# A change to a kernel

A Trainium2 kernel in raw Bass. Each change is traced through the code before it is run; then its result is given, and at the end why.

## The inputs

From the reference program:

~~~python
kernel_name = 'mk_dlrm_tower_d1_rec_r8_0fd68d'
~~~

The reference program's inputs, by name, type and shape:

~~~text
dense_ctx: float32 [512, 16]
ids: int32 [512, 32]
tbl_0: float32 [1000, 64]
tbl_1: float32 [1000, 64]
tbl_2: float32 [1000, 64]
tbl_3: float32 [12500, 64]
tbl_4: float32 [125000, 64]
tbl_5: float32 [12500, 64]
tbl_6: float32 [12500, 64]
tbl_7: float32 [1250, 64]
tbl_8: float32 [12500, 64]
tbl_9: float32 [12500, 64]
tbl_10: float32 [12500, 64]
tbl_11: float32 [12500, 64]
tbl_12: float32 [12500, 64]
tbl_13: float32 [12500, 64]
tbl_14: float32 [125000, 64]
tbl_15: float32 [1000, 64]
tbl_16: float32 [1000, 64]
tbl_17: float32 [12500, 64]
tbl_18: float32 [1250, 64]
tbl_19: float32 [12500, 64]
tbl_20: float32 [1250, 64]
tbl_21: float32 [12500, 64]
tbl_22: float32 [12500, 64]
tbl_23: float32 [1250, 64]
tbl_24: float32 [12500, 64]
tbl_25: float32 [1000, 64]
tbl_26: float32 [1000, 64]
tbl_27: float32 [1000, 64]
tbl_28: float32 [1000, 64]
tbl_29: float32 [1000, 64]
tbl_30: float32 [12500, 64]
tbl_31: float32 [12500, 64]
W_top1: float32 [512, 512]
b_top1: float32 [512]
W_top2: float32 [512, 256]
b_top2: float32 [256]
W_top3: float32 [256, 1]
L0_rec_kernel: float32 [64, 496, 64]
~~~

## The kernel

This version passes the check below.

~~~python
import concourse.bass as bass
from concourse import mybir
from contextlib import ExitStack
F32 = mybir.dt.float32
F32R = mybir.dt.float32r
I32 = mybir.dt.int32
MULT = mybir.AluOpType.mult
ADD = mybir.AluOpType.add
SUB = mybir.AluOpType.subtract
IS_EQUAL = mybir.AluOpType.is_equal
NOT_EQUAL = mybir.AluOpType.not_equal
COPY = mybir.ActivationFunctionType.Copy
RELU = mybir.ActivationFunctionType.Relu
P = 128
FEATURES, EMB, BATCH = 32, 64, 512
BTILES = BATCH // P
COUPLES = FEATURES // 2
TABLE_ROWS = (1000, 1000, 1000, 12500, 125000, 12500, 12500, 1250, 12500, 12500, 12500, 12500, 12500, 12500,
              125000, 1000, 1000, 12500, 1250, 12500, 1250, 12500, 12500, 1250, 12500, 1000, 1000, 1000, 1000,
              1000, 12500, 12500)
HOT_COUPLES = (0, 2, 3)
GATHERED = tuple(k for k in range(COUPLES) if k not in HOT_COUPLES)
HOT = 2 * len(HOT_COUPLES)
HOT_ROWS = 1000
HOT_CHUNKS = 8
HOT_PARTS = HOT_ROWS // HOT_CHUNKS
HOT_FEATURES = [n for n in range(FEATURES) if TABLE_ROWS[n] == HOT_ROWS][:HOT]
COLD_FEATURES = [n for n in range(FEATURES) if n not in HOT_FEATURES]
ORDER = [HOT_FEATURES[2 * HOT_COUPLES.index(k) + h] if k in HOT_COUPLES else
         COLD_FEATURES[2 * GATHERED.index(k) + h] for k in range(COUPLES) for h in range(2)]
TILES = [(j, m) for j in range(1, FEATURES) for m in range((j + 1) // 2)]
NTILES = len(TILES)
ROUND = 4
ROUNDS = NTILES // ROUND
CHUNK = 16
CHUNKS = NTILES // CHUNK
CHUNK_ROUNDS = CHUNK // ROUND
BLOCK_ROUNDS = P // (2 * ROUND)
BLOCKS = ROUNDS // BLOCK_ROUNDS
STRIP = 32
PAIRS = FEATURES * (FEATURES - 1) // 2
DENSE = 16
H1, H2 = 512, 256
H1T, H2T = H1 // P, H2 // P
X_SLOTS = 4
M_SLOTS = 3
HOT_SLOTS = 4
K_SLOTS = 3
PROD_SLOTS = 4
BIL_SLOTS = 3
def first_tile(couple):
    return couple * couple
def position(f):
    return 2 * HOT_COUPLES[f // 2] + f % 2
def couple_round(k):
    if k < 3:
        return 0
    slot_free = -(-first_tile(k - M_SLOTS + 1) // ROUND)
    ahead = (first_tile(k) - 12) // ROUND
    return max(slot_free, ahead, couple_round(k - 1) + 1)
def chunk_round(q):
    return max(0, CHUNK_ROUNDS * q - 5)
def high_round(q):
    return max(q > 1, chunk_round(q) - 3)
def z_row(tile, second):
    r = tile // ROUND
    return r // BLOCK_ROUNDS, STRIP * (tile % ROUND) + 2 * (r % BLOCK_ROUNDS) + second
def build(nc, ids, ids_hot, tables, kpairs, dense_rows, w1, b1, w2, b2, w3, out):
    couples_at, chunks_at, high_at = {}, {}, {}
    for k in range(COUPLES):
        couples_at.setdefault(couple_round(k), []).append(k)
    for q in range(CHUNKS):
        chunks_at.setdefault(chunk_round(q), []).append(q)
        high_at.setdefault(high_round(q), []).append(q)
    uses = []
    for r in range(ROUNDS):
        uses += [("hot", k) for k in couples_at.get(r, []) if k in HOT_COUPLES]
        uses += [("tiles", 2 * r), ("tiles", 2 * r + 1)]
    bil_slot = {use: n % BIL_SLOTS for n, use in enumerate(uses)}
    before = {use: uses[n - BIL_SLOTS] for n, use in enumerate(uses) if n >= BIL_SLOTS}
    ctx = ExitStack()
    with ctx:
        def sb(name, shape, dt=F32):
            return ctx.enter_context(nc.sbuf_tensor(name, shape, dt))
        def sem(name):
            return ctx.enter_context(nc.semaphore(name))
        ids_sb = sb("ids_sb", [P, BTILES, FEATURES], I32)
        x_rows = sb("x_rows", [P, X_SLOTS, BTILES, 2 * EMB])
        hot_row = sb("hot_row", [P, HOT_CHUNKS])
        hot_table = sb("hot_table", [P, 2, HOT_CHUNKS, 2, EMB], F32R)
        one_hot = sb("one_hot", [P, HOT_SLOTS, BATCH], F32R)
        ident = sb("ident", [P, P])
        x_t = sb("x_t", [P, COUPLES, BATCH])
        x_split = sb("x_split", [P, 2, 2, BATCH], F32R)
        moving = sb("moving", [P, M_SLOTS, 2, 2, BATCH], F32R)
        k_raw = sb("k_raw", [P, 2, CHUNK // 2 * P])
        k_split = sb("k_split", [P, 2, 2, CHUNK // 2 * P], F32R)
        k_st = sb("k_st", [P, K_SLOTS, CHUNK, P], F32R)
        prod = sb("prod", [P, PROD_SLOTS, 2, BATCH])
        pick = sb("pick", [P, 2 * STRIP - 2])
        late = sb("late", [P, 3, BLOCKS, BATCH])
        z_t = late[:, 0, :, :]
        dense_sb = late[:, 1, :, :]
        w1_sb = late[:, 2, :, :]
        b1_sb = sb("b1_sb", [P, H1T])
        w2_sb = sb("w2_sb", [P, H1T, H2])
        b2_sb = sb("b2_sb", [P, H2T])
        w3_sb = sb("w3_sb", [P, H2T])
        y_sb = sb("y_sb", [1, BATCH])
        early = late[:, :, :, :].rearrange("p a b n -> p (a b) n")
        hot_ids = early[:, 0:HOT, :].bitcast(I32)
        hot_raw = early[:, HOT:2 * HOT, :].rearrange("p f (c e) -> p f c e", e=EMB)
        h2_t = prod[:, 0, :, :]
        h1_t = prod[:, 1:3, :, :].rearrange("p a b n -> p (a b) n")
        bil = ctx.enter_context(nc.psum_tensor("bil", [P, BIL_SLOTS, 2, BATCH], F32))
        z_ps = ctx.enter_context(nc.psum_tensor("z_ps", [P, BATCH], F32))
        t_ps = ctx.enter_context(nc.psum_tensor("t_ps", [P, BATCH], F32))
        ids_in = sem("ids_in")
        weights_in = sem("weights_in")
        zeroed = sem("zeroed")
        pick_zeroed = sem("pick_zeroed")
        ident_ready = sem("ident_ready")
        pick_ready = sem("pick_ready")
        gathered = [sem(f"gathered{i}") for i in range(X_SLOTS)]
        rows_numbered = sem("rows_numbered")
        hot_in = [sem(f"hot_in{f}") for f in range(HOT)]
        hot_high = sem("hot_high")
        hot_low = sem("hot_low")
        hot_made = sem("hot_made")
        hot_used = sem("hot_used")
        hot_added = sem("hot_added")
        transposed = sem("transposed")
        x_high = sem("x_high")
        x_ready = sem("x_ready")
        x_low = sem("x_low")
        moving_ready = sem("moving_ready")
        k_in = [sem(f"k_in{i}") for i in range(2)]
        k_high = sem("k_high")
        k_low = sem("k_low")
        k_placed = [sem(f"k_placed{i}") for i in range(K_SLOTS)]
        bil_done = sem("bil_done")
        prod_done = sem("prod_done")
        summed = sem("summed")
        z_copied = sem("z_copied")
        h1_sum = sem("h1_sum")
        h1_ready = sem("h1_ready")
        h2_sum = sem("h2_sum")
        h2_ready = sem("h2_ready")
        y_sum = sem("y_sum")
        y_ready = sem("y_ready")
        y_out = sem("y_out")
        block = ctx.enter_context(nc.Block())
        @block.gpsimd
        def _(pool):
            pool.wait_ge(zeroed, 1)
            nc.gpsimd.affine_select(out=ident[:, :], in_=ident[:, :], compare_op=NOT_EQUAL, fill=1.0,
                                    base=0, pattern=[[-1, P]], channel_multiplier=1).then_inc(ident_ready, 1)
            nc.gpsimd.iota(hot_row[0:HOT_PARTS, :], pattern=[[1, HOT_CHUNKS]], base=0,
                           channel_multiplier=HOT_CHUNKS,
                           allow_small_or_imprecise_dtypes=True).then_inc(rows_numbered, 1)
            pool.wait_ge(ids_in, 16)
            for n, k in enumerate(GATHERED):
                if n >= X_SLOTS:
                    pool.wait_ge(transposed, n - X_SLOTS + 1)
                for half in range(2):
                    for c in range(BTILES):
                        nc.gpsimd.indirect_dma_start(
                            x_rows[:, n % X_SLOTS, c, half * EMB:(half + 1) * EMB], None, tables[2 * k + half],
                            bass.IndirectOffsetOnAxis(ap=ids_sb[:, c, 2 * k + half:2 * k + half + 1], axis=0),
                        ).then_inc(gathered[n % X_SLOTS], 16)
        @block.sync
        def _(sp):
            sp.dma_start(ids_sb[:, :, :], ids).then_inc(ids_in, 16)
            def load_hot(f):
                sp.dma_start(hot_ids[0:HOT_PARTS, f, :],
                             ids_hot[f:f + 1, :].broadcast_to([HOT_PARTS, BATCH])).then_inc(hot_in[f], 16)
                sp.dma_start(hot_raw[0:HOT_PARTS, f, :, :],
                             tables[position(f)].rearrange("(p c) e -> p c e", c=HOT_CHUNKS)).then_inc(hot_in[f], 16)
            for f in range(HOT):
                load_hot(f)
                if f == 1:
                    sp.dma_start(k_raw[:, 0, :], kpairs[0, :, :]).then_inc(k_in[0], 16)
            sp.dma_start(k_raw[:, 1, :], kpairs[1, :, :]).then_inc(k_in[1], 16)
            half = CHUNK // 2
            for q in range(CHUNKS):
                if q == 4:
                    sp.wait_ge(hot_low, HOT)
                    sp.wait_ge(hot_made, HOT_CHUNKS * HOT)
                    for dst, src in ((dense_sb, dense_rows), (w1_sb, w1), (b1_sb[:, :], b1),
                                     (w2_sb[:, :, :], w2), (b2_sb[:, :], b2), (w3_sb[:, :], w3)):
                        sp.dma_start(dst, src).then_inc(weights_in, 16)
                sp.wait_ge(k_high, q + 1)
                sp.wait_ge(k_low, q + 1)
                if q + 2 < CHUNKS:
                    sp.dma_start(k_raw[:, q % 2, :], kpairs[q + 2, :, :]).then_inc(k_in[q % 2], 16)
                if q >= K_SLOTS:
                    sp.wait_ge(bil_done, (q - K_SLOTS + 1) * CHUNK // 2)
                for tiles in range(2):
                    for part in range(2):
                        sp.dma_start(
                            k_st[part * EMB:(part + 1) * EMB, q % K_SLOTS, tiles * half:(tiles + 1) * half, :].bitcast(F32),
                            k_split[tiles * EMB:(tiles + 1) * EMB, q % 2, part, :].bitcast(F32).rearrange(
                                "p (t n) -> p t n", t=half),
                        ).then_inc(k_placed[q % K_SLOTS], 16)
            sp.wait_ge(y_ready, 1)
            sp.dma_start(out, y_sb[:, :]).then_inc(y_out, 16)
            sp.wait_ge(y_out, 16)
        @block.scalar
        def _(act):
            def split_k(q):
                act.wait_ge(k_in[q % 2], 16 * (q // 2 + 1))
                if q >= 2:
                    act.wait_ge(k_placed[(q - 2) % K_SLOTS], 64 * ((q - 2) // K_SLOTS + 1))
                nc.scalar.activation(k_split[:, q % 2, 0, :], k_raw[:, q % 2, :], COPY).then_inc(k_high, 1)
            def split_table(f):
                act.wait_ge(hot_in[f], 32)
                if f >= 2:
                    act.wait_ge(hot_used, HOT_CHUNKS * (f - 1))
                nc.scalar.activation(hot_table[0:HOT_PARTS, f % 2, :, 0, :], hot_raw[0:HOT_PARTS, f, :, :],
                                     COPY).then_inc(hot_high, 1)
            def wait_for_slot(k):
                if k >= M_SLOTS:
                    act.wait_ge(bil_done, (first_tile(k - M_SLOTS + 1) - 1) // 2 + 1)
                    if k - M_SLOTS in HOT_COUPLES:
                        act.wait_ge(hot_added, 2 * HOT_COUPLES.index(k - M_SLOTS) + 2)
            def prepare_hot(f):
                k = HOT_COUPLES[f // 2]
                slot = bil_slot["hot", k]
                act.wait_ge(hot_used, HOT_CHUNKS * (f + 1))
                wait_for_slot(k)
                for part in range(2):
                    for copy in range(2):
                        last = nc.scalar.activation(
                            moving[copy * EMB:(copy + 1) * EMB, k % M_SLOTS, f % 2, part, :],
                            bil[part * EMB:(part + 1) * EMB, slot, f % 2, :], COPY)
                last.then_inc(moving_ready, 1)
            def prepare_x(k):
                n = GATHERED.index(k)
                act.wait_ge(transposed, n + 1)
                s = n % 2
                if n >= 2:
                    act.wait_ge(x_low, n - 1)
                nc.scalar.activation(x_split[:, s, 0, :], t_ps[:, :], COPY).then_inc(x_high, 1)
                wait_for_slot(k)
                for feature in range(2):
                    rows = slice(feature * EMB, (feature + 1) * EMB)
                    for part in range(2):
                        if part == 0:
                            act.wait_ge(x_high, n + 1)
                        else:
                            act.wait_ge(x_low, n + 1)
                        for copy in range(2):
                            last = nc.scalar.activation(
                                moving[copy * EMB:(copy + 1) * EMB, k % M_SLOTS, feature, part, :],
                                x_split[rows, s, part, :].bitcast(F32), COPY)
                    last.then_inc(moving_ready, 1)
                    if feature == 0:
                        nc.scalar.activation(x_t[:, k, :], t_ps[:, :], COPY).then_inc(x_ready, 1)
            split_table(0)
            split_table(1)
            for r in range(ROUNDS):
                for q in high_at.get(r, []):
                    split_k(q)
                for k in couples_at.get(r, []):
                    if k in GATHERED:
                        prepare_x(k)
                        continue
                    for f in range(2 * HOT_COUPLES.index(k), 2 * HOT_COUPLES.index(k) + 2):
                        if f + 2 < HOT:
                            split_table(f + 2)
                        prepare_hot(f)
            act.wait_ge(weights_in, 16 * 6)
            for n in range(H1T):
                act.wait_ge(h1_sum, n + 1)
                nc.scalar.activation(h1_t[:, n, :], bil[:, n // 2, n % 2, :], RELU,
                                     bias=b1_sb[:, n:n + 1]).then_inc(h1_ready, 1)
            for n in range(H2T):
                act.wait_ge(h2_sum, n + 1)
                nc.scalar.activation(h2_t[:, n, :], bil[:, 2, n, :], RELU, bias=b2_sb[:, n:n + 1]).then_inc(h2_ready, 1)
            act.wait_ge(y_sum, 1)
            nc.scalar.activation(y_sb[:, :], t_ps[0:1, :], COPY).then_inc(y_ready, 1)
        @block.vector
        def _(dve):
            nc.vector.memset(ident[:, :], 0.0).then_inc(zeroed, 1)
            nc.vector.memset(pick[:, :], 0.0).then_inc(pick_zeroed, 1)
            dve.wait_ge(pick_zeroed, 1)
            nc.vector.memset(pick[0:EMB, STRIP - 2:STRIP - 1], 1.0)
            nc.vector.memset(pick[EMB:P, STRIP - 1:STRIP], 1.0).then_inc(pick_ready, 1)
            def split_k(q):
                dve.wait_ge(k_high, q + 1)
                nc.vector.tensor_tensor(k_split[:, q % 2, 1, :], k_raw[:, q % 2, :],
                                        k_split[:, q % 2, 0, :].bitcast(F32), SUB).then_inc(k_low, 1)
            def make_hot(f):
                dve.wait_ge(hot_high, f + 1)
                nc.vector.tensor_tensor(hot_table[0:HOT_PARTS, f % 2, :, 1, :], hot_raw[0:HOT_PARTS, f, :, :],
                                        hot_table[0:HOT_PARTS, f % 2, :, 0, :].bitcast(F32), SUB).then_inc(hot_low, 1)
                if f == 0:
                    dve.wait_ge(rows_numbered, 1)
                for c in range(HOT_CHUNKS):
                    made = f * HOT_CHUNKS + c
                    if made >= HOT_SLOTS:
                        dve.wait_ge(hot_used, made - HOT_SLOTS + 1)
                    nc.vector.tensor_scalar(one_hot[0:HOT_PARTS, made % HOT_SLOTS, :], hot_ids[0:HOT_PARTS, f, :],
                                            hot_row[0:HOT_PARTS, c:c + 1], None, IS_EQUAL).then_inc(hot_made, 1)
            def add_hot(f):
                rows = slice(f % 2 * EMB, f % 2 * EMB + EMB)
                k = HOT_COUPLES[f // 2]
                dve.wait_ge(moving_ready, position(f) + 1)
                nc.vector.tensor_tensor(x_t[rows, k, :], moving[EMB:P, k % M_SLOTS, f % 2, 0, :].bitcast(F32),
                                        moving[EMB:P, k % M_SLOTS, f % 2, 1, :].bitcast(F32),
                                        ADD).then_inc(hot_added, 1)
            def split_x(k):
                n = GATHERED.index(k)
                s = n % 2
                dve.wait_ge(x_high, n + 1)
                if n >= 2:
                    dve.wait_ge(moving_ready, 2 * GATHERED[n - 2] + 2)
                nc.vector.tensor_tensor(x_split[:, s, 1, :], t_ps[:, :],
                                        x_split[:, s, 0, :].bitcast(F32), SUB).then_inc(x_low, 1)
            starts = {first_tile(m + 1) - 1 for m in range(COUPLES)}
            def multiply(g):
                dve.wait_ge(bil_done, g + 1)
                if g >= PROD_SLOTS:
                    dve.wait_ge(summed, (g - PROD_SLOTS) // 2 + 1)
                for tile in (2 * g, 2 * g + 1):
                    m = TILES[tile][1]
                    if tile in starts:
                        if m in GATHERED:
                            dve.wait_ge(x_ready, GATHERED.index(m) + 1)
                        else:
                            dve.wait_ge(hot_added, 2 * HOT_COUPLES.index(m) + 2)
                slot = bil_slot["tiles", g]
                ma, mb = TILES[2 * g][1], TILES[2 * g + 1][1]
                if mb == ma + 1:
                    nc.vector.tensor_tensor(prod[:, g % PROD_SLOTS, :, :], bil[:, slot, :, :],
                                            x_t[:, ma:ma + 2, :], MULT).then_inc(prod_done, 1)
                else:
                    nc.vector.tensor_tensor(prod[:, g % PROD_SLOTS, 0, :], bil[:, slot, 0, :],
                                            x_t[:, ma, :], MULT)
                    nc.vector.tensor_tensor(prod[:, g % PROD_SLOTS, 1, :], bil[:, slot, 1, :],
                                            x_t[:, mb, :], MULT).then_inc(prod_done, 1)
            def finish_block(g):
                dve.wait_ge(summed, BLOCK_ROUNDS * (g + 1))
                if g == 0:
                    dve.wait_ge(weights_in, 16 * 6)
                nc.vector.tensor_tensor(z_t[:, g, :], z_ps[:, :], dense_sb[:, g, :], ADD).then_inc(z_copied, 1)
            prepared = []
            waiting = []
            for r in range(ROUNDS):
                for q in chunks_at.get(r, []):
                    if q > 1:
                        split_k(q)
                late_splits = []
                for k in couples_at.get(r, []) + [k for k in couples_at.get(r + 1, []) if k in HOT_COUPLES]:
                    if k in HOT_COUPLES:
                        for f in (2 * HOT_COUPLES.index(k), 2 * HOT_COUPLES.index(k) + 1):
                            if f >= HOT or f in prepared:
                                continue
                            prepared.append(f)
                            make_hot(f)
                            waiting.append(f)
                            if len(waiting) > 1:
                                add_hot(waiting.pop(0))
                            if f < 2:
                                split_k(f)
                    elif first_tile(k) // ROUND <= r:
                        split_x(k)
                    else:
                        late_splits.append(k)
                while waiting:
                    add_hot(waiting.pop(0))
                if r % BLOCK_ROUNDS == 1 and r > 1:
                    finish_block(r // BLOCK_ROUNDS - 1)
                multiply(2 * r)
                for k in late_splits:
                    split_x(k)
                multiply(2 * r + 1)
            finish_block(BLOCKS - 1)
        @block.tensor
        def _(pe):
            def wait_for_banks(*use):
                kind, n = before.get(use, (None, None))
                if kind == "tiles":
                    pe.wait_ge(prod_done, n + 1)
                if kind == "hot":
                    pe.wait_ge(moving_ready, 2 * n + 2)
            def look_up(f):
                pe.wait_ge(hot_low, f + 1)
                slot = bil_slot["hot", HOT_COUPLES[f // 2]]
                if f % 2 == 0:
                    wait_for_banks("hot", HOT_COUPLES[f // 2])
                for c in range(HOT_CHUNKS):
                    made = f * HOT_CHUNKS + c
                    pe.wait_ge(hot_made, made + 1)
                    nc.tensor.matmul(
                        bil[:, slot, f % 2, :], hot_table[0:HOT_PARTS, f % 2, c, :, :].rearrange("p a e -> p (a e)"),
                        one_hot[0:HOT_PARTS, made % HOT_SLOTS, :], start=(c == 0), stop=(c == HOT_CHUNKS - 1),
                    ).then_inc(hot_used, 1)
            def transpose(k):
                n = GATHERED.index(k)
                slot = n % X_SLOTS
                pe.wait_ge(gathered[slot], 16 * 2 * BTILES * (n // X_SLOTS + 1))
                if n >= 1:
                    pe.wait_ge(x_ready, n)
                    pe.wait_ge(x_low, n)
                for c in range(BTILES):
                    last = nc.tensor.transpose(t_ps[:, c * P:(c + 1) * P], x_rows[:, slot, c, :], ident[:, :])
                last.then_inc(transposed, 1)
            def contract(g):
                slot = bil_slot["tiles", g]
                wait_for_banks("tiles", g)
                for t in range(2):
                    tile = 2 * g + t
                    j = TILES[tile][0]
                    for part in range(2):
                        last = nc.tensor.matmul(
                            bil[:, slot, t, :], k_st[:, tile // CHUNK % K_SLOTS, tile % CHUNK, :],
                            moving[:, j // 2 % M_SLOTS, j % 2, part, :], start=(part == 0), stop=(part == 1))
                last.then_inc(bil_done, 1)
            def sum_round(r):
                g, s = r // BLOCK_ROUNDS, r % BLOCK_ROUNDS
                pe.wait_ge(prod_done, 2 * r + 2)
                if s == 0 and g >= 1:
                    pe.wait_ge(z_copied, g)
                for c in range(ROUND):
                    last = nc.tensor.matmul(
                        z_ps[c * STRIP:(c + 1) * STRIP, :],
                        pick[:, STRIP - 2 - 2 * s:2 * STRIP - 2 - 2 * s],
                        prod[:, (2 * r + c // 2) % PROD_SLOTS, c % 2, :],
                        start=(s == 0), stop=(s == BLOCK_ROUNDS - 1), tile_position=(0, c * STRIP))
                last.then_inc(summed, 1)
            pe.wait_ge(ident_ready, 1)
            pe.wait_ge(pick_ready, 1)
            ready = 0
            for r in range(ROUNDS):
                for k in couples_at.get(r, []):
                    if k in HOT_COUPLES:
                        look_up(2 * HOT_COUPLES.index(k))
                        look_up(2 * HOT_COUPLES.index(k) + 1)
                    else:
                        transpose(k)
                if r % CHUNK_ROUNDS == 0:
                    q = r // CHUNK_ROUNDS
                    pe.wait_ge(k_placed[q % K_SLOTS], 64 * (q // K_SLOTS + 1))
                for g in (2 * r, 2 * r + 1):
                    need = max(TILES[2 * g][0], TILES[2 * g + 1][0]) + 1
                    if need > ready:
                        pe.wait_ge(moving_ready, need)
                        ready = need
                    contract(g)
                if r >= 1:
                    sum_round(r - 1)
            sum_round(ROUNDS - 1)
            pe.wait_ge(weights_in, 16 * 6)
            pe.wait_ge(z_copied, BLOCKS - 1)
            for n in range(H1T):
                cols = slice(n * P, (n + 1) * P)
                for g in range(BLOCKS - 1):
                    nc.tensor.matmul(bil[:, n // 2, n % 2, :], w1_sb[:, g, cols], z_t[:, g, :],
                                     start=(g == 0), stop=False)
            pe.wait_ge(z_copied, BLOCKS)
            for n in range(H1T):
                nc.tensor.matmul(bil[:, n // 2, n % 2, :], w1_sb[:, BLOCKS - 1, n * P:(n + 1) * P],
                                 z_t[:, BLOCKS - 1, :], start=False, stop=True).then_inc(h1_sum, 1)
            for n in range(H1T):
                pe.wait_ge(h1_ready, n + 1)
                for m in range(H2T):
                    last = nc.tensor.matmul(bil[:, 2, m, :], w2_sb[:, n, m * P:(m + 1) * P], h1_t[:, n, :],
                                            start=(n == 0), stop=(n == H1T - 1))
                    if n == H1T - 1:
                        last.then_inc(h2_sum, 1)
            for m in range(H2T):
                pe.wait_ge(h2_ready, m + 1)
                last = nc.tensor.matmul(t_ps[0:1, :], w3_sb[:, m:m + 1], h2_t[:, m, :],
                                        start=(m == 0), stop=(m == H2T - 1))
            last.then_inc(y_sum, 1)
def kernel(**inputs):
    import numpy as np
    import concourse.bacc as bacc
    from concourse.bass_utils import run_bass_kernel_spmd
    first, second = np.triu_indices(FEATURES, k=1)
    number = {(int(i), int(j)): n for n, (i, j) in enumerate(zip(first, second))}
    def pair(tile, h):
        j, m = TILES[tile]
        if 2 * m + h == j:
            return PAIRS, False
        a, b = ORDER[2 * m + h], ORDER[j]
        return number[min(a, b), max(a, b)], b < a
    weight = np.asarray(inputs["L0_rec_kernel"])
    both = np.concatenate([weight.transpose(1, 0, 2), weight.transpose(1, 2, 0), np.zeros((1, EMB, EMB), weight.dtype)])
    pairs = [pair(t, h) for t in range(NTILES) for h in range(2)]
    padded = both[[2 * PAIRS if n == PAIRS else n + PAIRS * turned for n, turned in pairs]].transpose(1, 0, 2)
    kpairs = padded.reshape(EMB, CHUNKS, 2, CHUNK // 2 * P).transpose(1, 2, 0, 3).reshape(
        CHUNKS, P, CHUNK // 2 * P)
    w1 = np.asarray(inputs["W_top1"])
    row_of = np.full((BLOCKS, P), PAIRS)
    for t in range(NTILES):
        for h in range(2):
            row_of[z_row(t, h)] = pair(t, h)[0]
    dense_of = np.full((BLOCKS, P), DENSE)
    paddings = [z_row(t, 1) for t, (j, m) in enumerate(TILES) if 2 * m + 1 == j]
    for d, at in enumerate(paddings):
        row_of[at], dense_of[at] = PAIRS + d, d
    w1_rows = w1[row_of]
    dense = np.asarray(inputs["dense_ctx"]).T
    dense_rows = np.concatenate([dense, np.zeros((1, BATCH), dense.dtype)], axis=0)[dense_of]
    ids = np.asarray(inputs["ids"])[:, ORDER]
    arrays = {
        "ids": ids.reshape(BTILES, P, FEATURES).transpose(1, 0, 2),
        "ids_hot": ids[:, [position(f) for f in range(HOT)]].T,
        **{f"tbl_{n}": np.asarray(inputs[f"tbl_{n}"]) for n in range(FEATURES)},
        "kpairs": kpairs,
        "dense_rows": dense_rows.transpose(1, 0, 2),
        "w1": w1_rows.transpose(1, 0, 2),
        "b1": np.asarray(inputs["b_top1"]).reshape(H1T, P).T,
        "w2": np.asarray(inputs["W_top2"]).reshape(H1T, P, H2).transpose(1, 0, 2),
        "b2": np.asarray(inputs["b_top2"]).reshape(H2T, P).T,
        "w3": np.asarray(inputs["W_top3"]).reshape(H2T, P).T,
    }
    nc = bacc.Bacc("TRN2", target_bir_lowering=False, num_devices=1)
    aps = {}
    for name in list(arrays):
        array = np.ascontiguousarray(arrays.pop(name))
        arrays[name + "_dram"] = array
        aps[name] = nc.dram_tensor(name + "_dram", array.shape, mybir.dt.from_np(array.dtype),
                                   kind="ExternalInput").ap()
    out = nc.dram_tensor("out_dram", (BATCH, 1), F32, kind="ExternalOutput").ap()
    build(nc, aps["ids"], aps["ids_hot"], [aps[f"tbl_{n}"] for n in ORDER], aps["kpairs"], aps["dense_rows"],
          aps["w1"], aps["b1"], aps["w2"], aps["b2"], aps["w3"], out.rearrange("b o -> o b"))
    result = run_bass_kernel_spmd(nc, [arrays], core_ids=[0])
    return result.results[0]["out_dram"]
~~~

## The check

Each version is built for the chip and then run in the instruction-level simulator with its race detector on. The run must end, and the outputs must be finite and agree with the reference within bounds. A version can fail by a data race, a semaphore race, a deadlock, NaN or inf, wrong values, a read of memory that it has not written, or a refusal by the build. The simulator fills memory that was never written with NaN and refuses most reads of bytes that still belong to an earlier tile. The race detector takes semaphore waits and drains, with what follows from them, as order. Queue order serves between TensorE's matmuls and transposes, except in the row-tile case below; on another engine it does not order a compute instruction's write after an earlier compute instruction's read, whatever the distance. It also counts as data races, when nothing orders them, two engines on one PSUM bank and 32-partition quadrant, reads included; two matmuls from different row tiles of one tiling mode into one bank and quadrant; and two Pool instructions in which different Q7 cores both read or both write the same 16 partitions, the cores being counted from each operand's start partition. A wait on an engine's compute instruction covers its earlier compute instructions. Most reads of SBUF or PSUM bytes last written under another tensor's name are refused, padding included.

## Change 1, to the kernel above

~~~diff
--- before.py
+++ after.py
@@ -18,7 +18,7 @@
 TABLE_ROWS = (1000, 1000, 1000, 12500, 125000, 12500, 12500, 1250, 12500, 12500, 12500, 12500, 12500, 12500,
               125000, 1000, 1000, 12500, 1250, 12500, 1250, 12500, 12500, 1250, 12500, 1000, 1000, 1000, 1000,
               1000, 12500, 12500)
-HOT_COUPLES = (0, 2, 3)
+HOT_COUPLES = (0, 3)
 GATHERED = tuple(k for k in range(COUPLES) if k not in HOT_COUPLES)
 HOT = 2 * len(HOT_COUPLES)
 HOT_ROWS = 1000
~~~

### Trace

1. The single hunk changes `HOT_COUPLES` from (0, 2, 3) to (0, 3). Derived changes:
   - `GATHERED` becomes (1, 2, 4..15), 14 couples, and `HOT` becomes 4.
   - `HOT_FEATURES` becomes [0, 1, 2, 15], and `COLD_FEATURES` has 28 entries.
   - `position(f)` gives 0, 1, 6, 7.
   - `hot_ids` is `early[:, 0:4]`, `hot_raw` is `early[:, 4:8]`, and `hot_in` has 4 semaphores.
   - `bil_slot`, `before` and the n index of every gathered couple shift.

2. Shapes. NTILES = 2·(1+..+15)+16 = 256, ROUNDS = 64, BLOCKS = 4, so `early` has 12 rows and 8 are used. The 28 cold features fill 14·2 places of `ORDER`. `tables[6]` and `tables[7]` are features 2 and 15, 1000 rows each, so `(p c)` with c=8 gives 125 partitions. This closes.

3. Schedule. `couple_round(0..2)` = 0. For k=3: slot_free = ceil(1/4) = 1, ahead = -1, previous+1 = 1, so round 1. k=4 gives 2 and k=5 gives 3. `couples_at` is {0:[0,1,2], 1:[3], 2:[4], ...}.

4. Banks. `uses` begins hot0, tiles0, tiles1, hot3, tiles2, tiles3, tiles4, giving slots 0,1,2,0,1,2,0. `before[hot3]` is hot0, so `pe.wait_ge(moving_ready, 2)`, which follows both ScalarE reads of slot 0. `before[tiles4]` is hot3, so moving_ready 8. Bank reuse closes on those lines.

5. Shared slots early on. `split_table(2)` waits hot_used 8 before rewriting `hot_table` slot 0, and `split_table(3)` waits 16. `one_hot` slots are guarded by `dve.wait_ge(hot_used, made - HOT_SLOTS + 1)`. `transpose(2)` (n=1) waits x_ready 1 and x_low 1 before overwriting `t_ps`, covering both readers. No race appears here.

6. VectorE, round 0. Its list is `couples_at[0]` plus the hot couples of round 1: [0, 1, 2, 3].
   - k=0: make_hot(0), split_k(0), make_hot(1), add_hot(0), split_k(1).
   - k=1: `first_tile(1) // ROUND` = 0 <= 0, so split_x(1) at once.
   - k=2, now gathered: `first_tile(2) // ROUND` = 4//4 = 1 > 0, so `late_splits.append(k)`.
   - k=3: make_hot(2), add_hot(1), make_hot(3), add_hot(2), then add_hot(3) from the `while`.
   - Only then multiply(0), split_x(2), multiply(1).

   Question: can add_hot(2) finish while split_x(2) stands behind it?

7. `add_hot(2)` executes `dve.wait_ge(moving_ready, position(f) + 1)`, that is 7. ScalarE raises `moving_ready` in couple order: couple 0 to 2, couple 1 to 4, couple 2 to 6, couple 3 to 8. In `prepare_x(2)`, n=1, feature 0, part 1 runs `act.wait_ge(x_low, n + 1)`, that is x_low >= 2, ahead of that feature's `last.then_inc(moving_ready, 1)`. The second x_low increment comes only from split_x(2), the deferred instruction. So moving_ready stays at 4, x_low at 1, and the two queues wait on each other.

8. Is that point reached, or is something blocked earlier? ScalarE runs split_table(0..3), prepare_hot(0), prepare_hot(1), prepare_x(1) and enters prepare_x(2). TensorE finishes look_up(0), look_up(1), transpose(1) and transpose(2). contract(0) needs moving_ready 3 and contract(1) needs 4; both are available, and k_placed[0] 64 follows split_k(0). In round 1 look_up(2) waits hot_low 3, signalled inside make_hot(2) before its one-hots. make_hot(2) waits hot_used 13..20 and make_hot(3) waits 21..28; look_up(2) and look_up(3) supply these. add_hot(1) needs moving_ready 2. VectorE therefore arrives at add_hot(2).

9. Could TensorE, Pool or the DMAs release either side? `x_low` is incremented only in `split_x`, and `moving_ready` only in the two ScalarE prepare functions. TensorE's round 1 contract(2), tiles (4,0) and (4,1), needs moving_ready 5 and also stops. Pool fills its four `x_rows` slots and goes no further than `transposed` 2 allows. No engine breaks the cycle.

10. Later places. The q == 4 loads into `late` are guarded by `hot_low` >= 4 and `hot_made` >= 32, both matching the new HOT, but that stage is not reached. The executed prefix shows no unordered access in steps 4 and 5.

11. Weighing: the cycle of step 7 holds on every schedule and involves no data timing. VectorE holds at moving_ready 7 and ScalarE at x_low 2, in round 0. The forecast is a deadlock.

Verdict before the run: it deadlocks (chance of passing: 2 in 100).

### Result

The version deadlocked.

~~~text
DeadlockException: Deadlock detected!
simulate(): machine quiescent with 14 timeline(s) still parked — deadlock:
  Core 0: DVE waits for ACT, ACT waits for DVE.
  Core 0: DVE is stuck at I-970 (TensorTensor, kernel.py:309): moving_ready (Sem124) is 4 and must be >= 7. ACT I-599 (Activation, kernel.py:253) would add 1, but comes 1 instruction after I-598, where ACT is stuck; 27 more instructions would add to it.
  Core 0: ACT is stuck at I-598 (Activation, kernel.py:253): x_low (Sem123) is 1 and must be >= 2. DVE I-978 (TensorTensor, kernel
~~~

## Trying a fix

Step 7 found this cycle: DVE at `moving_ready` 4 of 7 is `add_hot(2)`, and ACT at `x_low` 1 of 2 is `prepare_x(2)`. The repair must place `split_x(2)` ahead of couple 3's `add_hot`; dropping its deferral there leaves the other late splits alone.

~~~diff
--- before.py
+++ after.py
@@ -364,5 +364,5 @@
                             if f < 2:
                                 split_k(f)
-                    elif first_tile(k) // ROUND <= r:
+                    elif first_tile(k) // ROUND <= r or k + 1 in HOT_COUPLES:
                         split_x(k)
                     else:
~~~

Only k=2 newly takes the immediate branch. Its `x_high` 2 needs `transpose(2)`, whose `x_ready` 1 and `x_low` 1 follow from couple 1, so no new cycle appears. Then `moving_ready` reaches 6, and `look_up(2)` and `look_up(3)` lead it to 8. The main risk is a fault hidden beyond round 0; the recounted slot and bank waits for couples 4 to 6 hold, which weighs towards a pass. Chance of passing: 93 in 100.

The patched version passed the check.

The run confirms the one-line patch: round 0 ends its wait cycle, and no second fault appears in the simulator; the patched version was not run on a chip. It cures the fault, since `split_x(2)` now really precedes `add_hot(2)`. Both hot couples stay as the change set them. Given up is `make_hot(2)`'s freedom to start before couple 2 is gathered and split. Deferring couple 3's `add_hot` calls past `split_x(2)` would be another place to mend.

## Why change 1 failed

The rule comes from the code: a queue may not wait on a count that needs an instruction standing behind it on the same queue.

The passing kernel's (0, 2, 3) kept couple 2 hot, so its round 0 deferred no split.

A chip would hang too: both engines wait on semaphores nobody can raise, and the Trainium skill names unsatisfiable waits as a cause of hangs.

The trace in hindsight. Steps 6 and 7 decided it: the first gives VectorE's queue order, the second the pair of waits that this order cannot meet. Step 8 matters as well: it shows that both engines reach those points, and the reported counts confirm it. Two slips leave the forecast as it is. Step 1 says that the n index of every gathered couple shifts, but couple 1 keeps n=0. Step 8 credits `look_up(2)` and `look_up(3)` with all the `hot_used` counts from 13 on, but 13 to 16 come from `look_up(1)`. The failing run did not reach the later loads into `late` of step 10; the patched version ran past them and passed, so no second fault was hidden behind the deadlock.

To carry over. When a change moves work between two paths that one in-order queue handles at different points, write out that queue's order for the mixed round, and check that no wait placed early needs, through another engine, an instruction deferred behind it.
